# A change to a kernel

A Trainium2 kernel in Tile. Each change is traced through the code before it is run; then its result is given, and at the end why.

## The inputs

From the reference program:

~~~python
kernel_name = 'mk_flamingo_gated_d1_seqx_r4_4e5f4d'
~~~

The reference program's inputs, by name, type and shape:

~~~text
x: float32 [8, 256, 512]
ctx_2048: float32 [8, 256, 512]
mask_BxS2_bk0: bool [8, 256]
g_xattn: float32 [1]
g_ffn: float32 [1]
L0_ffn_w_router: float32 [8, 512]
L0_ffn_w_gate: float32 [8, 192, 512]
L0_ffn_w_up: float32 [8, 192, 512]
L0_ffn_w_down: float32 [8, 512, 192]
~~~

## The kernel

This version passes the check below.

~~~python
import math
from contextlib import ExitStack
import concourse.bass as bass
import concourse.tile as tile
from concourse import mybir
from concourse.masks import make_identity
from concourse._compat import with_exitstack
FP = mybir.dt.float32
I32 = mybir.dt.int32
U32 = mybir.dt.uint32
AF = mybir.ActivationFunctionType
ALU = mybir.AluOpType
AX = mybir.AxisListType
PSUM = bass.MemoryType.PSUM
DRAM = bass.MemoryType.DRAM
PE, DVE, ACT, POOL, SP = (getattr(mybir.EngineType, n) for n in ("PE", "DVE", "Activation", "Pool", "SP"))
P = 128
B, S, D, M = 8, 256, 512, 256
E, I = 8, 192
T = B * S
TT = S // P
NT = T // P
HC = D // P
MC = M // P
IH = I // 2
NQ = 2 * NT + E - 1
EPS = 1e-5
SC = 1.0 / math.sqrt(D)
BIG = 1e30
@with_exitstack
def gated_xattn_moe(ctx: ExitStack, tc: tile.TileContext, x, ctxn, ctxT, mask, g_x, g_f, wr, wgu, wd, out):
    nc = tc.nc
    const = ctx.enter_context(tc.tile_pool(name="const", bufs=1))
    wp = ctx.enter_context(tc.tile_pool(name="w", bufs=1))
    xp = ctx.enter_context(tc.tile_pool(name="x", bufs=NT))
    cp = ctx.enter_context(tc.tile_pool(name="ctx", bufs=3))
    wk = ctx.enter_context(tc.tile_pool(name="work", bufs=1))
    sm_ = ctx.enter_context(tc.tile_pool(name="small", bufs=4))
    rt = ctx.enter_context(tc.tile_pool(name="route", bufs=1))
    ps = ctx.enter_context(tc.tile_pool(name="ps", bufs=8, space=PSUM))
    dr = ctx.enter_context(tc.tile_pool(name="dr", bufs=1, space=DRAM))
    def row(shape, name):
        return wk.tile(shape, FP, tag="row", bufs=10, name=name)
    def half(shape, name):
        return wk.tile(shape, FP, tag="half", bufs=8, name=name)
    def bank(shape, name):
        return ps.tile(shape, FP, tag="ps", name=name)
    ident = const.tile([P, P], FP, name="ident")
    make_identity(nc, ident)
    ones = const.tile([P, P], FP, name="ones")
    nc.gpsimd.memset(ones, 1.0)
    below = const.tile([P, P], FP, name="below")
    nc.gpsimd.affine_select(out=below, in_=ones, pattern=[[1, P]], compare_op=ALU.is_gt, fill=0.0,
                            base=0, channel_multiplier=-1)
    col = const.tile([P, P], FP, name="col")
    nc.gpsimd.iota(col, pattern=[[1, P]], base=0, channel_multiplier=0, allow_small_or_imprecise_dtypes=True)
    tok = const.tile([P, NT], FP, name="tok")
    nc.gpsimd.iota(tok, pattern=[[P, NT]], base=0, channel_multiplier=1, allow_small_or_imprecise_dtypes=True)
    cnt = const.tile([P, NT], FP, name="cnt")
    nc.gpsimd.iota(cnt, pattern=[[P, NT]], base=0, channel_multiplier=0, allow_small_or_imprecise_dtypes=True)
    keep = const.tile([P, E, NT], FP, name="keep")
    nc.gpsimd.memset(keep, 1.0)
    nc.gpsimd.memset(keep[:, :, 0:1], 0.0)
    mhalf = const.tile([P, 1], FP, name="mhalf")
    nc.gpsimd.memset(mhalf, -0.5)
    xs, cs = [], []
    for b in range(B):
        for t in range(TT):
            xt = xp.tile([P, D], FP, tag="xt", name=f"x_{b}_{t}")
            xs.append(xt)
    def load_batch(b):
        for t in range(TT):
            r = b * S + t * P
            nc.sync.dma_start(out=xs[b * TT + t], in_=x[r:r + P, :])
        mk = cp.tile([P, M], mask.dtype, tag="mk", name=f"mk_{b}")
        nc.sync.dma_start(out=mk, in_=mask[b:b + 1, :].broadcast_to([P, M]))
        cT = cp.tile([P, HC, M], FP, tag="cT", name=f"cT_{b}")
        nc.sync.dma_start(out=cT, in_=ctxT[b])
        cn = cp.tile([P, MC, D], FP, tag="cn", name=f"cn_{b}")
        nc.sync.dma_start(out=cn, in_=ctxn[b].rearrange("(c p) d -> p c d", p=P))
        cs.append((mk, cT, cn))
    load_batch(0)
    gates = const.tile([P, 2], FP, name="gates")
    nc.sync.dma_start(out=gates[:, 0:1], in_=g_x.unsqueeze(0).broadcast_to([P, 1]))
    nc.sync.dma_start(out=gates[:, 1:2], in_=g_f.unsqueeze(0).broadcast_to([P, 1]))
    tg = const.tile([P, 2], FP, name="tg")
    nc.scalar.activation(tg, gates, AF.Tanh)
    hg = const.tile([P, 1], FP, name="hg")
    nc.vector.tensor_scalar(hg, tg[:, 1:2], 0.5, None, ALU.mult)
    wr_sb = wp.tile([P, HC, E], FP, name="wr_sb")
    nc.sync.dma_start(out=wr_sb, in_=wr)
    load_batch(1)
    load_batch(2)
    wgu_sb = wp.tile([P, HC, E * 2 * I], FP, name="wgu_sb")
    wd_sb = wp.tile([IH, 2, E * D], FP, name="wd_sb")
    def load_expert(e):
        nc.sync.dma_start(out=wgu_sb[:, :, e * 2 * I:(e + 1) * 2 * I], in_=wgu[:, :, e * 2 * I:(e + 1) * 2 * I])
        nc.sync.dma_start(out=wd_sb[:, :, e * D:(e + 1) * D], in_=wd[:, :, e * D:(e + 1) * D])
    xn_d = dr.tile([T, D], FP, name="xn_d")
    y_d = dr.tile([NQ * P, D], FP, name="y_d")
    lg = rt.tile([P, NT, E], FP, name="lg")
    mx = rt.tile([P, NT, 8], FP, name="mx")
    ix = rt.tile([P, NT, 8], U32, name="ix")
    KEEP = {}
    def stats(src, nm):
        st = sm_.tile([P, 6], FP, tag="st", name=f"st_{nm}")
        nc.vector.bn_stats(st, src)
        mv = sm_.tile([P, 2], FP, tag="mv", name=f"mv_{nm}")
        nc.vector.bn_aggr(mv, st)
        rs = sm_.tile([P, 1], FP, tag="rs", name=f"rs_{nm}")
        nc.vector.tensor_scalar(mv[:, 1:2], mv[:, 1:2], EPS, None, ALU.add)
        nc.gpsimd.tensor_tensor(rs, mv[:, 1:2], mhalf, ALU.pow)
        return mv, rs
    def turned(src, nm, n=P):
        pt = bank([P, HC, n], f"pt_{nm}")
        for c in range(HC):
            nc.tensor.transpose(pt[:, c, :], src[:, c * P:(c + 1) * P], ident)
        dst = wk.tile([P, HC, n], FP, tag="xT", bufs=4, name=f"xT_{nm}")
        nc.scalar.copy(dst, pt)
        return dst
    def batch_head(b):
        mk = cs[b][0]
        neg = half([P, M], f"neg_{b}")
        nc.vector.tensor_scalar(neg, mk, -1.0, BIG, ALU.add, ALU.mult)
        vg = sm_.tile([P, 1], FP, tag="vg", name=f"vg_{b}")
        nc.vector.tensor_reduce(vg, mk, AX.X, ALU.max)
        nc.vector.tensor_mul(vg, vg, tg[:, 0:1])
        KEEP["neg", b], KEEP["vg", b] = neg, vg
    def a_stats(i):
        KEEP["mva", i], KEEP["rsa", i] = stats(xs[i], f"a{i}")
    def a_norm(i):
        mv, rs = KEEP.pop(("mva", i)), KEEP.pop(("rsa", i))
        nb = sm_.tile([P, 1], FP, tag="nb", name=f"nb_{i}")
        nc.vector.scalar_tensor_tensor(nb, mv[:, 0:1], -1.0, rs, ALU.mult, ALU.mult)
        y = row([P, D], f"xa_{i}")
        nc.scalar.activation(y, xs[i], AF.Identity, bias=nb, scale=rs)
        KEEP["xa", i] = y
    def a_turn(i):
        KEEP["xaT", i] = turned(KEEP.pop(("xa", i)), f"a{i}")
    def a_scores(i):
        xT, cT = KEEP.pop(("xaT", i)), cs[i // TT][1]
        psc = bank([P, M], f"psc_{i}")
        for c in range(HC):
            nc.tensor.matmul(psc, lhsT=xT[:, c, :], rhs=cT[:, c, :], start=(c == 0), stop=(c == HC - 1))
        sc = half([P, M], f"sc_{i}")
        nmx = sm_.tile([P, 1], FP, tag="nmx", name=f"nmx_{i}")
        nc.vector.tensor_tensor_reduce(sc, psc, KEEP["neg", i // TT], -SC, BIG, ALU.add, ALU.min, nmx)
        pr = half([P, M], f"pr_{i}")
        den = sm_.tile([P, 1], FP, tag="den", name=f"den_{i}")
        nc.scalar.activation(pr, sc, AF.Exp, bias=nmx, scale=-1.0, accum_out=den)
        r = sm_.tile([P, 1], FP, tag="r", name=f"r_{i}")
        KEEP["pr", i], KEEP["r", i], KEEP["den", i] = pr, r, den
    def a_probs(i):
        pr = KEEP.pop(("pr", i))
        ppt = bank([P, MC, P], f"ppt_{i}")
        for c in range(MC):
            nc.tensor.transpose(ppt[:, c, :], pr[:, c * P:(c + 1) * P], ident)
        prT = half([P, MC, P], f"prT_{i}")
        nc.scalar.copy(prT, ppt)
        r, den = KEEP["r", i], KEEP.pop(("den", i))
        nc.vector.reciprocal(r, den)
        nc.vector.tensor_mul(r, r, KEEP["vg", i // TT])
        KEEP["prT", i] = prT
    def a_values(i):
        prT, cn = KEEP.pop(("prT", i)), cs[i // TT][2]
        pav = bank([P, D], f"pav_{i}")
        for c in range(MC):
            nc.tensor.matmul(pav, lhsT=prT[:, c, :], rhs=cn[:, c, :], start=(c == 0), stop=(c == MC - 1))
        nc.vector.scalar_tensor_tensor(xs[i], pav, KEEP.pop(("r", i)), xs[i], ALU.mult, ALU.add)
        KEEP["mvf", i], KEEP["rsf", i] = stats(xs[i], f"f{i}")
    def f_norm(i):
        mv, rs = KEEP.pop(("mvf", i)), KEEP.pop(("rsf", i))
        y = row([P, D], f"xf_{i}")
        nc.vector.tensor_scalar(y, xs[i], mv[:, 0:1], rs, ALU.subtract, ALU.mult)
        nc.gpsimd.dma_start(out=xn_d[i * P:(i + 1) * P, :], in_=y)
        KEEP["xf", i] = y
    def f_turn(i):
        KEEP["xfT", i] = turned(KEEP.pop(("xf", i)), f"f{i}")
    def f_logits(i):
        xT = KEEP.pop(("xfT", i))
        plg = bank([P, E], f"plg_{i}")
        for c in range(HC):
            nc.tensor.matmul(plg, lhsT=xT[:, c, :], rhs=wr_sb[:, c, :], start=(c == 0), stop=(c == HC - 1))
        nc.vector.tensor_copy(lg[:, i, :], plg)
        nc.vector.max(mx[:, i, :], lg[:, i, :])
        nc.vector.max_index(ix[:, i, :], mx[:, i, :], lg[:, i, :])
    def on(f, i):
        if 0 <= i < NT:
            f(i)
    with tc.manual_schedule(engines={PE, DVE, ACT, POOL, SP}):
        a_stats(0)
        batch_head(0)
        a_stats(1)
        a_norm(0)
        for s in range(NT + 5):
            on(a_stats, s + 2)
            on(a_turn, s)
            on(a_norm, s + 1)
            on(f_logits, s - 4)
            on(a_probs, s - 2)
            if s % TT == 0 and 0 < s < NT:
                batch_head(s // TT)
            on(a_scores, s - 1)
            on(a_values, s - 2)
            on(f_turn, s - 3)
            on(f_norm, s - 2)
            if s % TT == 1 and s // TT + 3 < B:
                load_batch(s // TT + 3)
            if 3 <= s < 3 + E:
                load_expert(s - 3)
    K2 = 2 * NT
    ixf = rt.tile([P, NT, 2], FP, name="ixf")
    nc.vector.tensor_copy(ixf, ix[:, :, 0:2])
    ex = rt.tile([P, NT], FP, name="ex")
    nc.vector.tensor_sub(ex, mx[:, :, 1], mx[:, :, 0])
    nc.scalar.activation(ex, ex, AF.Exp)
    w12 = rt.tile([P, 2, NT], FP, name="w12")
    one = rt.tile([P, NT], FP, name="one")
    nc.vector.tensor_scalar(one, ex, 1.0, None, ALU.add)
    nc.vector.reciprocal(one, one)
    nc.vector.tensor_scalar(w12[:, 0, :], one, hg, None, ALU.mult)
    nc.vector.tensor_mul(w12[:, 1, :], ex, w12[:, 0, :])
    m1 = rt.tile([P, E, NT], FP, name="m1")
    m2 = rt.tile([P, E, NT], FP, name="m2")
    both = rt.tile([P, E, NT], FP, name="both")
    ecol = col[:, 0:E].unsqueeze(2).broadcast_to([P, E, NT])
    for m, k in ((m1, 0), (m2, 1)):
        nc.vector.tensor_tensor(m, ecol, ixf[:, :, k].unsqueeze(1).broadcast_to([P, E, NT]), ALU.is_equal)
    nc.vector.tensor_add(both, m1, m2)
    ppx = bank([P, E, NT], "ppx")
    nc.tensor.matmul(ppx, lhsT=below, rhs=both, start=True, stop=True)
    ptt = bank([P, E, NT], "ptt")
    nc.tensor.matmul(ptt, lhsT=ones, rhs=both, start=True, stop=True)
    tot = rt.tile([P, E, NT], FP, name="tot")
    nc.vector.tensor_copy(tot, ptt)
    inc = rt.tile([P, E, NT], FP, name="inc")
    nc.vector.tensor_tensor_scan(inc.rearrange("p e t -> p (e t)"), keep.rearrange("p e t -> p (e t)"),
                                 tot.rearrange("p e t -> p (e t)"), 0.0, ALU.mult, ALU.add)
    rank = rt.tile([P, E, NT], FP, name="rank")
    nc.vector.tensor_sub(rank, inc, tot)
    nc.vector.tensor_add(rank, rank, ppx)
    more = rt.tile([P, E, NT], FP, name="more")
    nc.vector.tensor_tensor(more, inc[:, :, NT - 1:NT].broadcast_to([P, E, NT]),
                            cnt.unsqueeze(1).broadcast_to([P, E, NT]), ALU.is_gt)
    nti = rt.tile([P, E], FP, name="nti")
    nc.vector.tensor_reduce(nti, more, AX.X, ALU.add)
    end = rt.tile([P, E], FP, name="end")
    nc.vector.tensor_tensor_scan(end, ones[:, 0:E], nti, 0.0, ALU.mult, ALU.add)
    base = rt.tile([P, E], FP, name="base")
    nc.vector.tensor_sub(base, end, nti)
    nc.vector.scalar_tensor_tensor(rank, base.unsqueeze(2).broadcast_to([P, E, NT]), float(P), rank, ALU.mult, ALU.add)
    pos = rt.tile([P, 2, NT], FP, name="pos")
    for k, m in enumerate((m1, m2)):
        nc.vector.tensor_mul(m, m, rank)
        nc.vector.tensor_reduce(pos[:, k, :], m.rearrange("p e t -> p t e"), AX.X, ALU.add)
    posi = rt.tile([P, 2, NT], I32, name="posi")
    nc.vector.tensor_copy(posi, pos)
    qr_i = rt.tile([P, 2, K2], I32, name="qr_i")
    flat = posi.rearrange("p k t -> p (k t)")
    nc.vector.tensor_scalar(qr_i[:, 0, :], flat, 7, None, ALU.arith_shift_right)
    nc.vector.tensor_scalar(qr_i[:, 1, :], flat, P - 1, None, ALU.bitwise_and)
    qr = rt.tile([P, 2, K2], FP, name="qr")
    nc.vector.tensor_copy(qr, qr_i)
    later = rt.tile([1, NQ, E - 1], FP, name="later")
    nc.vector.tensor_tensor(later, col[0:1, 0:NQ].unsqueeze(2).broadcast_to([1, NQ, E - 1]),
                            end[0:1, 0:E - 1].unsqueeze(1).broadcast_to([1, NQ, E - 1]), ALU.is_ge)
    eq = rt.tile([1, NQ], FP, name="eq")
    nc.vector.tensor_reduce(eq, later, AX.X, ALU.add)
    eqi = rt.tile([1, NQ], I32, name="eqi")
    nc.vector.tensor_copy(eqi, eq)
    val = rt.tile([P, K2, 2, NQ], FP, name="val")
    at_q = rt.tile([P, K2, NQ], FP, name="at_q")
    nc.vector.tensor_tensor(at_q, col[:, 0:NQ].unsqueeze(1).broadcast_to([P, K2, NQ]),
                            qr[:, 0, :].unsqueeze(2).broadcast_to([P, K2, NQ]), ALU.is_equal)
    for k in range(2):
        nc.vector.tensor_tensor(val[:, k * NT:(k + 1) * NT, 0, :], at_q[:, k * NT:(k + 1) * NT, :],
                                tok.unsqueeze(2).broadcast_to([P, NT, NQ]), ALU.mult)
    nc.vector.tensor_tensor(val[:, :, 1, :], at_q,
                            w12.rearrange("p k t -> p (k t)").unsqueeze(2).broadcast_to([P, K2, NQ]), ALU.mult)
    plist = bank([P, 2 * NQ], "plist")
    CH = 8
    for c in range(K2 // CH):
        at_r = rt.tile([P, CH, P], FP, tag="at_r", bufs=2, name=f"at_r_{c}")
        nc.vector.tensor_tensor(at_r, col.unsqueeze(1).broadcast_to([P, CH, P]),
                                qr[:, 1, c * CH:(c + 1) * CH].unsqueeze(2).broadcast_to([P, CH, P]), ALU.is_equal)
        for j in range(CH):
            k = c * CH + j
            nc.tensor.matmul(plist, lhsT=at_r[:, j, :], rhs=val[:, k].rearrange("p a q -> p (a q)"),
                             start=(k == 0), stop=(k == K2 - 1))
    ids = rt.tile([P, NQ], U32, name="ids")
    nc.vector.tensor_copy(ids, plist[:, 0:NQ])
    wq = rt.tile([P, NQ], FP, name="wq")
    nc.vector.tensor_copy(wq, plist[:, NQ:2 * NQ])
    xgT, gu, hh = {}, {}, {}
    ex_q = {}
    def gather(q):
        xg = row([P, D], f"xg_{q}")
        nc.gpsimd.indirect_dma_start(out=xg, out_offset=None, in_=xn_d[:, :],
                                     in_offset=bass.IndirectOffsetOnAxis(ap=ids[:, q:q + 1], axis=0))
        return xg
    def turn(q):
        xgT[q] = turned(xg[q], f"g{q}")
    def gate_up(q):
        v = nc.values_load(eqi[0:1, q:q + 1], engines=[PE], min_val=0, max_val=E - 1,
                           skip_runtime_bounds_check_because="a sum of seven comparisons")
        ex_q[q] = v
        pgu = bank([P, 2 * I], f"pgu_{q}")
        for c in range(HC):
            nc.tensor.matmul(pgu, lhsT=xgT[q][:, c, :], rhs=wgu_sb[:, c, bass.ds(v * (2 * I), 2 * I)],
                             start=(c == 0), stop=(c == HC - 1))
        th = half([P, I], f"th_{q}")
        nc.scalar.activation(th, pgu[:, 0:I], AF.Tanh, scale=0.5)
        nc.vector.scalar_tensor_tensor(th, th, 1.0, pgu[:, 0:I], ALU.add, ALU.mult)
        h = half([P, I], f"h_{q}")
        nc.vector.tensor_mul(h, th, pgu[:, I:2 * I])
        hh[q] = h
    hTs = {}
    def flip(q):
        pht = bank([IH, 2, P], f"pht_{q}")
        for k in range(2):
            nc.tensor.transpose(pht[:, k, :], hh[q][:, k * IH:(k + 1) * IH], ident)
        hT = half([IH, 2, P], f"hT_{q}")
        nc.vector.tensor_copy(hT, pht)
        hTs[q] = hT
    def down(q):
        hT = hTs[q]
        py = bank([P, D], f"py_{q}")
        for k in range(2):
            nc.tensor.matmul(py, lhsT=hT[:, k, :], rhs=wd_sb[:, k, bass.ds(ex_q[q] * D, D)],
                             start=(k == 0), stop=(k == 1))
        y = row([P, D], f"y_{q}")
        nc.scalar.activation(y, py, AF.Copy, scale=wq[:, q:q + 1])
        nc.sync.dma_start(out=y_d[q * P:(q + 1) * P, :], in_=y)
    AHEAD = 4
    xg = [gather(q) for q in range(AHEAD)]
    with tc.manual_schedule(engines={PE, DVE, ACT, POOL}):
        turn(0)
        turn(1)
        for q in range(NQ + 2):
            if q + AHEAD < NQ:
                xg.append(gather(q + AHEAD))
            if q < NQ:
                gate_up(q)
            if 1 <= q <= NQ:
                flip(q - 1)
            if q + 2 < NQ:
                turn(q + 2)
            if q >= 2:
                down(q - 2)
    for g in range(NT):
        yy = []
        for k in range(2):
            yg = row([P, D], f"yg_{g}_{k}")
            nc.gpsimd.indirect_dma_start(out=yg, out_offset=None, in_=y_d[:, :],
                                         in_offset=bass.IndirectOffsetOnAxis(ap=posi[:, k, g:g + 1].bitcast(U32), axis=0))
            yy.append(yg)
        for yg in yy:
            nc.vector.tensor_add(xs[g], xs[g], yg)
        nc.sync.dma_start(out=out[g * P:(g + 1) * P, :], in_=xs[g])
def kernel(x, ctx_2048, mask_BxS2_bk0, g_xattn, g_ffn, L0_ffn_w_router, L0_ffn_w_gate, L0_ffn_w_up, L0_ffn_w_down):
    import numpy as np
    import concourse.bacc as bacc
    from concourse.bass_utils import run_bass_kernel_spmd
    x, ctxn, mask, g_x, g_f, wr, wg, wu, wd = (np.asarray(a) for a in (
        x, ctx_2048, mask_BxS2_bk0, g_xattn, g_ffn, L0_ffn_w_router, L0_ffn_w_gate, L0_ffn_w_up, L0_ffn_w_down))
    c = np.ascontiguousarray
    wgu = np.concatenate([wg, wu], axis=1)
    arrays = {
        "x": c(x.reshape(T, D)),
        "ctxn": c(ctxn),
        "ctxT": c(ctxn.reshape(B, M, HC, P).transpose(0, 3, 2, 1)),
        "mask": c(mask),
        "g_x": c(g_x),
        "g_f": c(g_f),
        "wr": c(wr.reshape(E, HC, P).transpose(2, 1, 0)),
        "wgu": c(wgu.reshape(E * 2 * I, HC, P).transpose(2, 1, 0)),
        "wd": c(wd.reshape(E, D, 2, IH).transpose(3, 2, 0, 1).reshape(IH, 2, E * D)),
    }
    nc = bacc.Bacc("TRN2", target_bir_lowering=False, num_devices=1)
    args = [nc.dram_tensor(k, a.shape, mybir.dt.from_np(a.dtype), kind="ExternalInput").ap() for k, a in arrays.items()]
    args.append(nc.dram_tensor("out", (T, D), FP, kind="ExternalOutput").ap())
    with tile.TileContext(nc) as tc:
        gated_xattn_moe(tc, *args)
    r = run_bass_kernel_spmd(nc, [arrays], core_ids=[0])
    return r.results[0]["out"].reshape(B, S, D)
~~~

## The check

Each version is built for the chip and then run in the instruction-level simulator with its race detector on. The run must end, and the outputs must be finite and agree with the reference within bounds. A version can fail by a data race, a semaphore race, a deadlock, NaN or inf, wrong values, a read of memory that it has not written, or a refusal by the build. The simulator fills memory that was never written with NaN and refuses most reads of bytes that still belong to an earlier tile. Tile gives a tile its slot at its first write; tiles of one tag take their slots in the order in which the code first writes them, while other ready work may be reordered; a deadlock over slots is found when the kernel is built.

## Change 1, to the kernel above

~~~diff
--- before.py
+++ after.py
@@ -23,7 +23,13 @@
 HC = D // P
 MC = M // P
 IH = I // 2
-NQ = 2 * NT + E - 1
+EJ = E + 1
+NL = 2 * EJ
+LT = T // P
+NQ = NT + E - 1
+Q2 = 32
+NS = Q2 + NQ
+N0 = NT + 3
 EPS = 1e-5
 SC = 1.0 / math.sqrt(D)
 BIG = 1e30
@@ -49,20 +55,34 @@
     make_identity(nc, ident)
     ones = const.tile([P, P], FP, name="ones")
     nc.gpsimd.memset(ones, 1.0)
+    mhalf = const.tile([P, 1], FP, name="mhalf")
+    nc.gpsimd.memset(mhalf, -0.5)
+    warm = const.tile([P, 1], FP, name="warm")
+    nc.scalar.activation(warm, mhalf, AF.Exp)
     below = const.tile([P, P], FP, name="below")
     nc.gpsimd.affine_select(out=below, in_=ones, pattern=[[1, P]], compare_op=ALU.is_gt, fill=0.0,
                             base=0, channel_multiplier=-1)
-    col = const.tile([P, P], FP, name="col")
-    nc.gpsimd.iota(col, pattern=[[1, P]], base=0, channel_multiplier=0, allow_small_or_imprecise_dtypes=True)
-    tok = const.tile([P, NT], FP, name="tok")
-    nc.gpsimd.iota(tok, pattern=[[P, NT]], base=0, channel_multiplier=1, allow_small_or_imprecise_dtypes=True)
-    cnt = const.tile([P, NT], FP, name="cnt")
-    nc.gpsimd.iota(cnt, pattern=[[P, NT]], base=0, channel_multiplier=0, allow_small_or_imprecise_dtypes=True)
-    keep = const.tile([P, E, NT], FP, name="keep")
+    rest = const.tile([P, P], FP, name="rest")
+    nc.gpsimd.affine_select(out=rest, in_=ones, pattern=[[-1, P]], compare_op=ALU.is_ge, fill=0.0,
+                            base=0, channel_multiplier=1)
+    ecol = const.tile([P, 2, EJ], FP, name="ecol")
+    nc.gpsimd.iota(ecol, pattern=[[0, 2], [1, EJ]], base=0, channel_multiplier=0, allow_small_or_imprecise_dtypes=True)
+    lbase = const.tile([1, NL], FP, name="lbase")
+    nc.gpsimd.iota(lbase, pattern=[[T, NL]], base=0, channel_multiplier=0, allow_small_or_imprecise_dtypes=True)
+    ltile = const.tile([P, NL], FP, name="ltile")
+    nc.gpsimd.iota(ltile, pattern=[[-LT, NL]], base=0, channel_multiplier=0, allow_small_or_imprecise_dtypes=True)
+    nc.gpsimd.tensor_scalar(ltile[:, E:EJ], ltile[:, E:EJ], float(Q2), None, ALU.add)
+    keep = const.tile([P, NL], FP, name="keep")
     nc.gpsimd.memset(keep, 1.0)
-    nc.gpsimd.memset(keep[:, :, 0:1], 0.0)
-    mhalf = const.tile([P, 1], FP, name="mhalf")
-    nc.gpsimd.memset(mhalf, -0.5)
+    nc.gpsimd.memset(keep[:, E:EJ], 0.0)
+    qv = const.tile([P, 1], FP, name="qv")
+    nc.gpsimd.iota(qv, pattern=[[0, 1]], base=0, channel_multiplier=1, allow_small_or_imprecise_dtypes=True)
+    iw = const.tile([P, NT, 2, 2], FP, name="iw")
+    nc.gpsimd.iota(iw[:, :, :, 0], pattern=[[P, NT], [0, 2]], base=0, channel_multiplier=1,
+                   allow_small_or_imprecise_dtypes=True)
+    none = const.tile([P, NL * LT, 2], FP, name="none")
+    nc.gpsimd.memset(none, 0.0)
+    nc.gpsimd.memset(none[:, :, 0:1], float(T))
     xs, cs = [], []
     for b in range(B):
         for t in range(TT):
@@ -84,9 +104,7 @@
     nc.sync.dma_start(out=gates[:, 0:1], in_=g_x.unsqueeze(0).broadcast_to([P, 1]))
     nc.sync.dma_start(out=gates[:, 1:2], in_=g_f.unsqueeze(0).broadcast_to([P, 1]))
     tg = const.tile([P, 2], FP, name="tg")
-    nc.scalar.activation(tg, gates, AF.Tanh)
     hg = const.tile([P, 1], FP, name="hg")
-    nc.vector.tensor_scalar(hg, tg[:, 1:2], 0.5, None, ALU.mult)
     wr_sb = wp.tile([P, HC, E], FP, name="wr_sb")
     nc.sync.dma_start(out=wr_sb, in_=wr)
     load_batch(1)
@@ -96,11 +114,17 @@
     def load_expert(e):
         nc.sync.dma_start(out=wgu_sb[:, :, e * 2 * I:(e + 1) * 2 * I], in_=wgu[:, :, e * 2 * I:(e + 1) * 2 * I])
         nc.sync.dma_start(out=wd_sb[:, :, e * D:(e + 1) * D], in_=wd[:, :, e * D:(e + 1) * D])
-    xn_d = dr.tile([T, D], FP, name="xn_d")
-    y_d = dr.tile([NQ * P, D], FP, name="y_d")
-    lg = rt.tile([P, NT, E], FP, name="lg")
+    xn_d = dr.tile([T + 1, D], FP, name="xn_d")
+    x2_d = dr.tile([T + 1, D], FP, name="x2_d")
+    acc_d = dr.tile([T + 1, D], FP, name="acc_d")
+    list_d = dr.tile([NL * T, 2], FP, name="list_d")
+    nc.gpsimd.dma_start(out=list_d.rearrange("(p r) c -> p r c", p=P), in_=none)
+    for d in (xn_d, x2_d, acc_d):
+        nc.gpsimd.dma_start(out=d[T:T + 1, :], in_=none[0:1].rearrange("p r c -> p (r c)")[:, 0:D])
     mx = rt.tile([P, NT, 8], FP, name="mx")
     ix = rt.tile([P, NT, 8], U32, name="ix")
+    rank = bank([P, NL], "rank")
+    nc.tensor.matmul(rank, lhsT=ones[0:1, :], rhs=lbase, start=True, stop=True)
     KEEP = {}
     def stats(src, nm):
         st = sm_.tile([P, 6], FP, tag="st", name=f"st_{nm}")
@@ -124,7 +148,6 @@
         nc.vector.tensor_scalar(neg, mk, -1.0, BIG, ALU.add, ALU.mult)
         vg = sm_.tile([P, 1], FP, tag="vg", name=f"vg_{b}")
         nc.vector.tensor_reduce(vg, mk, AX.X, ALU.max)
-        nc.vector.tensor_mul(vg, vg, tg[:, 0:1])
         KEEP["neg", b], KEEP["vg", b] = neg, vg
     def a_stats(i):
         KEEP["mva", i], KEEP["rsa", i] = stats(xs[i], f"a{i}")
@@ -159,7 +182,7 @@
         nc.scalar.copy(prT, ppt)
         r, den = KEEP["r", i], KEEP.pop(("den", i))
         nc.vector.reciprocal(r, den)
-        nc.vector.tensor_mul(r, r, KEEP["vg", i // TT])
+        nc.vector.tensor_scalar(r, r, KEEP["vg", i // TT], tg[:, 0:1], ALU.mult, ALU.mult)
         KEEP["prT", i] = prT
     def a_values(i):
         prT, cn = KEEP.pop(("prT", i)), cs[i // TT][2]
@@ -172,7 +195,8 @@
         mv, rs = KEEP.pop(("mvf", i)), KEEP.pop(("rsf", i))
         y = row([P, D], f"xf_{i}")
         nc.vector.tensor_scalar(y, xs[i], mv[:, 0:1], rs, ALU.subtract, ALU.mult)
-        nc.gpsimd.dma_start(out=xn_d[i * P:(i + 1) * P, :], in_=y)
+        nc.sync.dma_start(out=x2_d[i * P:(i + 1) * P, :], in_=xs[i])
+        nc.sync.dma_start(out=xn_d[i * P:(i + 1) * P, :], in_=y)
         KEEP["xf", i] = y
     def f_turn(i):
         KEEP["xfT", i] = turned(KEEP.pop(("xf", i)), f"f{i}")
@@ -181,9 +205,48 @@
         plg = bank([P, E], f"plg_{i}")
         for c in range(HC):
             nc.tensor.matmul(plg, lhsT=xT[:, c, :], rhs=wr_sb[:, c, :], start=(c == 0), stop=(c == HC - 1))
-        nc.vector.tensor_copy(lg[:, i, :], plg)
-        nc.vector.max(mx[:, i, :], lg[:, i, :])
-        nc.vector.max_index(ix[:, i, :], mx[:, i, :], lg[:, i, :])
+        KEEP["plg", i] = plg
+    def f_choose(i):
+        plg = KEEP.pop(("plg", i))
+        nc.vector.max(mx[:, i, :], plg)
+        nc.vector.max_index(ix[:, i, :], mx[:, i, :], plg)
+        m = sm_.tile([P, 2, EJ], FP, tag="m", name=f"m_{i}")
+        nc.vector.tensor_tensor(m, ecol, ix[:, i, 0:2].unsqueeze(2).broadcast_to([P, 2, EJ]), ALU.is_equal)
+        KEEP["m", i] = m
+        if i % TT == TT - 1:
+            weights(i - TT + 1, i + 1)
+    def weights(lo, hi):
+        n = hi - lo
+        d = sm_.tile([P, n], FP, tag="d", name=f"d_{lo}")
+        nc.vector.tensor_sub(d, mx[:, lo:hi, 1], mx[:, lo:hi, 0])
+        nc.scalar.activation(d, d, AF.Exp)
+        o = sm_.tile([P, n], FP, tag="o", name=f"o_{lo}")
+        nc.vector.tensor_scalar(o, d, 1.0, None, ALU.add)
+        nc.vector.reciprocal(o, o)
+        nc.vector.tensor_scalar(iw[:, lo:hi, 0, 1], o, hg, None, ALU.mult)
+        nc.vector.tensor_mul(iw[:, lo:hi, 1, 1], d, iw[:, lo:hi, 0, 1])
+    def f_rank(i):
+        m = KEEP["m", i].rearrange("p k e -> p (k e)")
+        nc.tensor.matmul(rank, lhsT=below, rhs=m, start=False, stop=True)
+        at = sm_.tile([P, 2, EJ], FP, tag="at", name=f"at_{i}")
+        nc.vector.tensor_mul(at, KEEP["m", i], rank.rearrange("p (k e) -> p k e", k=2))
+        pos = sm_.tile([P, 2], U32, tag="pos", name=f"pos_{i}")
+        with nc.allow_low_precision(reason="whole numbers under 2 ** 16"):
+            nc.vector.tensor_reduce(pos, at, AX.X, ALU.add)
+        nc.tensor.matmul(rank, lhsT=rest, rhs=KEEP.pop(("m", i)).rearrange("p k e -> p (k e)"), start=False, stop=True)
+        KEEP["pos", i] = pos
+    def f_list(i):
+        pos = KEEP.pop(("pos", i))
+        for k in range(2):
+            free(nc.gpsimd.indirect_dma_start(
+                out=list_d[:, :], out_offset=bass.IndirectOffsetOnAxis(ap=pos[:, k:k + 1], axis=0),
+                in_=iw[:, i, k, :], in_offset=None), "list")
+    spacer = const.tile([1, 1], FP, name="spacer")
+    def free(inst, group):
+        nc.gpsimd.memset(spacer, 0.0)
+        inst = inst.ins
+        tc.declare_no_dep(inst, group=group, reason="other rows")
+        tc.add_to_no_dep_group(group, inst)
     def on(f, i):
         if 0 <= i < NT:
             f(i)
@@ -192,171 +255,148 @@
         batch_head(0)
         a_stats(1)
         a_norm(0)
-        for s in range(NT + 5):
+        for s in range(NT + 6):
             on(a_stats, s + 2)
             on(a_turn, s)
             on(a_norm, s + 1)
+            if s == 1:
+                nc.scalar.activation(tg, gates, AF.Tanh)
+                nc.vector.tensor_scalar(hg, tg[:, 1:2], 0.5, None, ALU.mult)
             on(f_logits, s - 4)
+            on(f_rank, s - 5)
             on(a_probs, s - 2)
             if s % TT == 0 and 0 < s < NT:
                 batch_head(s // TT)
             on(a_scores, s - 1)
+            on(f_choose, s - 4)
             on(a_values, s - 2)
             on(f_turn, s - 3)
             on(f_norm, s - 2)
+            on(f_list, s - 5)
             if s % TT == 1 and s // TT + 3 < B:
                 load_batch(s // TT + 3)
             if 3 <= s < 3 + E:
                 load_expert(s - 3)
-    K2 = 2 * NT
-    ixf = rt.tile([P, NT, 2], FP, name="ixf")
-    nc.vector.tensor_copy(ixf, ix[:, :, 0:2])
-    ex = rt.tile([P, NT], FP, name="ex")
-    nc.vector.tensor_sub(ex, mx[:, :, 1], mx[:, :, 0])
-    nc.scalar.activation(ex, ex, AF.Exp)
-    w12 = rt.tile([P, 2, NT], FP, name="w12")
-    one = rt.tile([P, NT], FP, name="one")
-    nc.vector.tensor_scalar(one, ex, 1.0, None, ALU.add)
-    nc.vector.reciprocal(one, one)
-    nc.vector.tensor_scalar(w12[:, 0, :], one, hg, None, ALU.mult)
-    nc.vector.tensor_mul(w12[:, 1, :], ex, w12[:, 0, :])
-    m1 = rt.tile([P, E, NT], FP, name="m1")
-    m2 = rt.tile([P, E, NT], FP, name="m2")
-    both = rt.tile([P, E, NT], FP, name="both")
-    ecol = col[:, 0:E].unsqueeze(2).broadcast_to([P, E, NT])
-    for m, k in ((m1, 0), (m2, 1)):
-        nc.vector.tensor_tensor(m, ecol, ixf[:, :, k].unsqueeze(1).broadcast_to([P, E, NT]), ALU.is_equal)
-    nc.vector.tensor_add(both, m1, m2)
-    ppx = bank([P, E, NT], "ppx")
-    nc.tensor.matmul(ppx, lhsT=below, rhs=both, start=True, stop=True)
-    ptt = bank([P, E, NT], "ptt")
-    nc.tensor.matmul(ptt, lhsT=ones, rhs=both, start=True, stop=True)
-    tot = rt.tile([P, E, NT], FP, name="tot")
-    nc.vector.tensor_copy(tot, ptt)
-    inc = rt.tile([P, E, NT], FP, name="inc")
-    nc.vector.tensor_tensor_scan(inc.rearrange("p e t -> p (e t)"), keep.rearrange("p e t -> p (e t)"),
-                                 tot.rearrange("p e t -> p (e t)"), 0.0, ALU.mult, ALU.add)
-    rank = rt.tile([P, E, NT], FP, name="rank")
-    nc.vector.tensor_sub(rank, inc, tot)
-    nc.vector.tensor_add(rank, rank, ppx)
-    more = rt.tile([P, E, NT], FP, name="more")
-    nc.vector.tensor_tensor(more, inc[:, :, NT - 1:NT].broadcast_to([P, E, NT]),
-                            cnt.unsqueeze(1).broadcast_to([P, E, NT]), ALU.is_gt)
-    nti = rt.tile([P, E], FP, name="nti")
-    nc.vector.tensor_reduce(nti, more, AX.X, ALU.add)
-    end = rt.tile([P, E], FP, name="end")
-    nc.vector.tensor_tensor_scan(end, ones[:, 0:E], nti, 0.0, ALU.mult, ALU.add)
-    base = rt.tile([P, E], FP, name="base")
-    nc.vector.tensor_sub(base, end, nti)
-    nc.vector.scalar_tensor_tensor(rank, base.unsqueeze(2).broadcast_to([P, E, NT]), float(P), rank, ALU.mult, ALU.add)
-    pos = rt.tile([P, 2, NT], FP, name="pos")
-    for k, m in enumerate((m1, m2)):
-        nc.vector.tensor_mul(m, m, rank)
-        nc.vector.tensor_reduce(pos[:, k, :], m.rearrange("p e t -> p t e"), AX.X, ALU.add)
-    posi = rt.tile([P, 2, NT], I32, name="posi")
-    nc.vector.tensor_copy(posi, pos)
-    qr_i = rt.tile([P, 2, K2], I32, name="qr_i")
-    flat = posi.rearrange("p k t -> p (k t)")
-    nc.vector.tensor_scalar(qr_i[:, 0, :], flat, 7, None, ALU.arith_shift_right)
-    nc.vector.tensor_scalar(qr_i[:, 1, :], flat, P - 1, None, ALU.bitwise_and)
-    qr = rt.tile([P, 2, K2], FP, name="qr")
-    nc.vector.tensor_copy(qr, qr_i)
-    later = rt.tile([1, NQ, E - 1], FP, name="later")
-    nc.vector.tensor_tensor(later, col[0:1, 0:NQ].unsqueeze(2).broadcast_to([1, NQ, E - 1]),
-                            end[0:1, 0:E - 1].unsqueeze(1).broadcast_to([1, NQ, E - 1]), ALU.is_ge)
-    eq = rt.tile([1, NQ], FP, name="eq")
-    nc.vector.tensor_reduce(eq, later, AX.X, ALU.add)
-    eqi = rt.tile([1, NQ], I32, name="eqi")
-    nc.vector.tensor_copy(eqi, eq)
-    val = rt.tile([P, K2, 2, NQ], FP, name="val")
-    at_q = rt.tile([P, K2, NQ], FP, name="at_q")
-    nc.vector.tensor_tensor(at_q, col[:, 0:NQ].unsqueeze(1).broadcast_to([P, K2, NQ]),
-                            qr[:, 0, :].unsqueeze(2).broadcast_to([P, K2, NQ]), ALU.is_equal)
-    for k in range(2):
-        nc.vector.tensor_tensor(val[:, k * NT:(k + 1) * NT, 0, :], at_q[:, k * NT:(k + 1) * NT, :],
-                                tok.unsqueeze(2).broadcast_to([P, NT, NQ]), ALU.mult)
-    nc.vector.tensor_tensor(val[:, :, 1, :], at_q,
-                            w12.rearrange("p k t -> p (k t)").unsqueeze(2).broadcast_to([P, K2, NQ]), ALU.mult)
-    plist = bank([P, 2 * NQ], "plist")
-    CH = 8
-    for c in range(K2 // CH):
-        at_r = rt.tile([P, CH, P], FP, tag="at_r", bufs=2, name=f"at_r_{c}")
-        nc.vector.tensor_tensor(at_r, col.unsqueeze(1).broadcast_to([P, CH, P]),
-                                qr[:, 1, c * CH:(c + 1) * CH].unsqueeze(2).broadcast_to([P, CH, P]), ALU.is_equal)
-        for j in range(CH):
-            k = c * CH + j
-            nc.tensor.matmul(plist, lhsT=at_r[:, j, :], rhs=val[:, k].rearrange("p a q -> p (a q)"),
-                             start=(k == 0), stop=(k == K2 - 1))
-    ids = rt.tile([P, NQ], U32, name="ids")
-    nc.vector.tensor_copy(ids, plist[:, 0:NQ])
-    wq = rt.tile([P, NQ], FP, name="wq")
-    nc.vector.tensor_copy(wq, plist[:, NQ:2 * NQ])
-    xgT, gu, hh = {}, {}, {}
-    ex_q = {}
-    def gather(q):
-        xg = row([P, D], f"xg_{q}")
-        nc.gpsimd.indirect_dma_start(out=xg, out_offset=None, in_=xn_d[:, :],
+        u = rt.tile([P, NL], I32, name="u")
+        nc.vector.tensor_scalar(u, rank, float(P - 1), None, ALU.add)
+        nc.vector.tensor_scalar(u, u, 7, None, ALU.arith_shift_right)
+        nti = rt.tile([P, NL], FP, name="nti")
+        nc.vector.tensor_tensor(nti, u, ltile, ALU.add)
+        end = rt.tile([P, NL], FP, name="end")
+        nc.vector.tensor_tensor_scan(end, keep, nti, 0.0, ALU.mult, ALU.add)
+        past = rt.tile([P, NL - 1], FP, name="past")
+        nc.vector.tensor_scalar(past, end[:, 0:NL - 1], qv, None, ALU.is_le)
+        j = rt.tile([P, 1], FP, name="j")
+        nc.vector.tensor_reduce(j, past, AX.X, ALU.add)
+        begin = rt.tile([P, 1], FP, name="begin")
+        nc.vector.tensor_tensor_reduce(past, past, end[:, 0:NL - 1], 1.0, 0.0, ALU.mult, ALU.max, begin)
+        at = rt.tile([P, 1], FP, name="at")
+        nc.vector.tensor_scalar(at, j, float(LT), qv, ALU.mult, ALU.add)
+        src = rt.tile([P, 1], U32, name="src")
+        nc.vector.tensor_sub(src, at, begin)
+        lists = rt.tile([NS, P, 2], FP, name="lists")
+        nc.gpsimd.indirect_dma_start(out=lists.rearrange("q r c -> q (r c)"), out_offset=None,
+                                     in_=list_d.rearrange("(q r) c -> q (r c)", r=P),
+                                     in_offset=bass.IndirectOffsetOnAxis(ap=src[0:NS, :], axis=0))
+        pj = bank([1, NS], "pj")
+        nc.tensor.transpose(pj, j[0:NS, :], ident[0:NS, 0:NS])
+        eqi = rt.tile([1, NS], I32, name="eqi")
+        nc.vector.tensor_scalar(eqi[:, 0:Q2], pj[:, 0:Q2], float(E - 1), None, ALU.min)
+        nc.vector.tensor_scalar(eqi[:, Q2:NS], pj[:, Q2:NS], float(EJ), float(E - 1), ALU.subtract, ALU.min)
+        nt_i = rt.tile([1, 2], I32, name="nt_i")
+        nc.vector.tensor_copy(nt_i[:, 0:1], end[0:1, E - 1:E])
+        nc.vector.tensor_scalar(nt_i[:, 1:2], end[0:1, NL - 1:NL], float(Q2), None, ALU.subtract)
+        pid = bank([P, 2, NS], "pid")
+        for c in range(2):
+            nc.tensor.transpose(pid[:, c, :], lists[:, :, c], ident[0:NS, 0:NS])
+        ids = rt.tile([P, NS], U32, name="ids")
+        nc.vector.tensor_copy(ids, pid[:, 0, :])
+        wq = rt.tile([P, NS], FP, name="wq")
+        nc.vector.tensor_copy(wq, pid[:, 1, :])
+    def gather(src, q, name):
+        g = row([P, D], f"{name}_{q}")
+        nc.gpsimd.indirect_dma_start(out=g, out_offset=None, in_=src[:, :],
                                      in_offset=bass.IndirectOffsetOnAxis(ap=ids[:, q:q + 1], axis=0))
-        return xg
+        KEEP[name, q] = g
+    def scatter(dst, q, z, group):
+        free(nc.gpsimd.indirect_dma_start(out=dst, out_offset=bass.IndirectOffsetOnAxis(ap=ids[:, q:q + 1], axis=0),
+                                          in_=z, in_offset=None, bounds_check=T - 1, oob_is_err=False), group)
     def turn(q):
-        xgT[q] = turned(xg[q], f"g{q}")
+        KEEP["xgT", q] = turned(KEEP.pop(("xg", q)), f"g{q}")
     def gate_up(q):
         v = nc.values_load(eqi[0:1, q:q + 1], engines=[PE], min_val=0, max_val=E - 1,
-                           skip_runtime_bounds_check_because="a sum of seven comparisons")
-        ex_q[q] = v
+                           skip_runtime_bounds_check_because="a count of comparisons, at most E - 1")
+        KEEP["v", q] = v
+        xgT = KEEP.pop(("xgT", q))
         pgu = bank([P, 2 * I], f"pgu_{q}")
         for c in range(HC):
-            nc.tensor.matmul(pgu, lhsT=xgT[q][:, c, :], rhs=wgu_sb[:, c, bass.ds(v * (2 * I), 2 * I)],
+            nc.tensor.matmul(pgu, lhsT=xgT[:, c, :], rhs=wgu_sb[:, c, bass.ds(v * (2 * I), 2 * I)],
                              start=(c == 0), stop=(c == HC - 1))
         th = half([P, I], f"th_{q}")
         nc.scalar.activation(th, pgu[:, 0:I], AF.Tanh, scale=0.5)
         nc.vector.scalar_tensor_tensor(th, th, 1.0, pgu[:, 0:I], ALU.add, ALU.mult)
         h = half([P, I], f"h_{q}")
         nc.vector.tensor_mul(h, th, pgu[:, I:2 * I])
-        hh[q] = h
-    hTs = {}
+        KEEP["h", q] = h
     def flip(q):
+        h = KEEP.pop(("h", q))
         pht = bank([IH, 2, P], f"pht_{q}")
         for k in range(2):
-            nc.tensor.transpose(pht[:, k, :], hh[q][:, k * IH:(k + 1) * IH], ident)
+            nc.tensor.transpose(pht[:, k, :], h[:, k * IH:(k + 1) * IH], ident)
         hT = half([IH, 2, P], f"hT_{q}")
         nc.vector.tensor_copy(hT, pht)
-        hTs[q] = hT
+        KEEP["hT", q] = hT
     def down(q):
-        hT = hTs[q]
+        hT, v = KEEP.pop(("hT", q)), KEEP.pop(("v", q))
         py = bank([P, D], f"py_{q}")
         for k in range(2):
-            nc.tensor.matmul(py, lhsT=hT[:, k, :], rhs=wd_sb[:, k, bass.ds(ex_q[q] * D, D)],
+            nc.tensor.matmul(py, lhsT=hT[:, k, :], rhs=wd_sb[:, k, bass.ds(v * D, D)],
                              start=(k == 0), stop=(k == 1))
-        y = row([P, D], f"y_{q}")
-        nc.scalar.activation(y, py, AF.Copy, scale=wq[:, q:q + 1])
-        nc.sync.dma_start(out=y_d[q * P:(q + 1) * P, :], in_=y)
-    AHEAD = 4
-    xg = [gather(q) for q in range(AHEAD)]
-    with tc.manual_schedule(engines={PE, DVE, ACT, POOL}):
-        turn(0)
-        turn(1)
-        for q in range(NQ + 2):
-            if q + AHEAD < NQ:
-                xg.append(gather(q + AHEAD))
-            if q < NQ:
-                gate_up(q)
-            if 1 <= q <= NQ:
-                flip(q - 1)
-            if q + 2 < NQ:
-                turn(q + 2)
-            if q >= 2:
-                down(q - 2)
-    for g in range(NT):
-        yy = []
-        for k in range(2):
-            yg = row([P, D], f"yg_{g}_{k}")
-            nc.gpsimd.indirect_dma_start(out=yg, out_offset=None, in_=y_d[:, :],
-                                         in_offset=bass.IndirectOffsetOnAxis(ap=posi[:, k, g:g + 1].bitcast(U32), axis=0))
-            yy.append(yg)
-        for yg in yy:
-            nc.vector.tensor_add(xs[g], xs[g], yg)
-        nc.sync.dma_start(out=out[g * P:(g + 1) * P, :], in_=xs[g])
+        if q < Q2:
+            x2 = KEEP.pop(("x2", q))
+            nc.vector.scalar_tensor_tensor(x2, py, wq[:, q:q + 1], x2, ALU.mult, ALU.add)
+            scatter(acc_d[:, :], q, x2, "acc")
+        else:
+            y = row([P, D], f"y_{q}")
+            nc.scalar.activation(y, py, AF.Copy, scale=wq[:, q:q + 1])
+            KEEP["y", q] = y
+    def add(q):
+        y, a = KEEP.pop(("y", q)), KEEP.pop(("acc", q))
+        nc.vector.tensor_add(y, y, a)
+        scatter(out, q, y, "out")
+    AHEAD, LAG = 4, 4
+    def run(qs, side=None, after=None):
+        n = len(qs)
+        def at(f, s, *more):
+            if 0 <= s < n:
+                f(*more[:1], qs[s], *more[1:]) if more else f(qs[s])
+        for s in range(min(AHEAD, n)):
+            at(gather, s, xn_d, "xg")
+        for s in range(min(2, n)):
+            at(turn, s)
+        for s in range(n + LAG):
+            at(gather, s + AHEAD, xn_d, "xg")
+            if s < n and qs[s] < Q2:
+                at(gather, s, x2_d, "x2")
+            at(gate_up, s)
+            at(flip, s - 1)
+            at(turn, s + 2)
+            at(down, s - 2)
+            if side and s >= 2 and s - 2 < n and qs[s - 2] == after:
+                side()
+            if 0 <= s - 3 < n and qs[s - 3] >= Q2:
+                at(gather, s - 3, acc_d, "acc")
+            if 0 <= s - LAG < n and qs[s - LAG] >= Q2:
+                at(add, s - LAG)
+    def more_tiles(k):
+        if N0 < NQ:
+            v = nc.values_load(nt_i[0:1, k:k + 1], engines=[PE, DVE, ACT, POOL, SP], min_val=0, max_val=NQ,
+                               skip_runtime_bounds_check_because="tiles that the lists fill")
+            with tc.If(v > N0):
+                run(range(k * Q2 + N0, k * Q2 + NQ))
+    with tc.manual_schedule(engines={PE, DVE, ACT, POOL, SP}):
+        run([*range(N0), *range(Q2, Q2 + N0)], lambda: more_tiles(0), N0 - 1)
+        more_tiles(1)
 def kernel(x, ctx_2048, mask_BxS2_bk0, g_xattn, g_ffn, L0_ffn_w_router, L0_ffn_w_gate, L0_ffn_w_up, L0_ffn_w_down):
     import numpy as np
     import concourse.bacc as bacc
~~~

### Trace

1. The diff in order.
   - Constants: `EJ=9`, `NL=18`, `LT=16`, `NQ=23`, `Q2=32`, `NS=55`, `N0=19`.
   - New const tiles: `rest`, `ecol`, `lbase`, `ltile`, `keep [P,18]`, `qv`, `iw`, `none`, `warm`, `spacer`.
   - `tg`/`hg` are computed at `s == 1`; `vg` loses its multiply and `a_probs` takes `tg` as a second scalar.
   - DRAM: `xn_d`, `x2_d`, `acc_d` of 2049 rows, and `list_d [36864,2]`.
   - PSUM: `rank` holds one of the 8 banks through the first phase.
   - `f_norm` stores on the sync queue; `f_choose`, `weights`, `f_rank`, `f_list` are new.
   - The routing block is replaced by `u`, `end`, `src`, `lists`, `eqi`, `ids`, `wq`.
   - The expert phase becomes `run`, with `tc.If` around the tiles from `N0` on.

2. Is `rank` accumulated correctly? `matmul(rank, lhsT=ones[0:1, :], rhs=lbase, start=True...)` gives column j the value 2048j on all 128 partitions and sets its bits. Later matmuls use `start=False`, so by the Trainium skill's PSUM rule they add. `below[p,j]` is 1 for j-p>0 and `rest[p,j]` is 1 for p-j>=0; together they are all ones. For tile 0 DVE reads base plus earlier tokens of the tile, then `rest` completes the tile count. Another tile's start flag clears only its own bank. The largest value is below 36864, exact in fp32. This holds.

3. DVE reads `rank` between two PE writes. These accesses go through one tile, so RAW and WAR are tracked; `stop=True` ends each write. `tensor_mul(at, KEEP["m", i], rank...)` has one PSUM input. `max_index` has `mx` in SBUF and `plg` in PSUM, also one. Legal.

4. Definition order. `f_rank(i)` runs at s=i+5 and `f_choose(i)` at s=i+4, so `m` exists. `f_list(0)` at s=5 needs tile 0's weight, which `weights(0,2)` writes in `f_choose(1)` at s=5; `on(f_choose, s - 4)` stands before `on(f_list, s - 5)`. For i=15, `f_choose` is at s=19, rank and list at s=20, and the range ends at s=21. `tg` is written at s=1, before `a_probs(0)` reads it at s=2. `hg` is first read at s=5.

5. List writes. Position is (9k+e)·2048 plus a unique count, so no two scattered rows coincide. Column E has `m`=0 in both halves. `none` is 18·16=288 rows per partition, 128·288=36864 rows, filling `list_d` with id 2048 and weight 0. That fill is not in group "list", so the scatters keep their dependency on it. Whether the tracker keeps every scatter before the later gather is inside `declare_no_dep`, which is not printed.

6. Tile arithmetic. `u` = 16j + ceil(count/128); `ltile` = -16j, with 32 added at column 8. The scan gives end[0..7] cumulative; `keep[8]`=0 makes end[8]=32; then 32 plus the second cumulative. The worst cumulative is 16+7=23, at most NQ. For q=31: j=8, begin=end[7]>=16, src=128+15 at most, an empty list. For q=32: j is at least 9 and begin 32, src=16j. For q=54 past the end: j=17, src<=272+6. All are below 288. `eqi` is min(j,7) and min(j-9,7), within 0..7.

7. `tensor_tensor_reduce(past, past, ..., 1.0, 0.0, mult, max, begin)` follows the argument order used by the scores. `j` is reduced before `past` is overwritten. `lists` is 55 partitions by 1024 bytes; transposes yield [128,55] twice, 440 bytes of a bank. `pj` is [1,55]. Fits.

8. Padding rows. Id 2048 reads row T of `xn_d`, `x2_d` and `acc_d`; each is initialised by `d[T:T+1, :]` from 512 finite values out of 576. Its results are scaled by weight 0, and `bounds_check=T - 1, oob_is_err=False` drops the scatter. Nothing unwritten is read.

9. Is every `acc_d` row written before its read? Each token is once in the first lists, tiles 0..end[7]-1. Tiles 0..18 always run; 19..22 run when end[7]>19. The If is entered at s=20, and the first `acc` gather is at s-3=19, s=22. The gather is outside the scatters' group, so RAW stands. Second lists cover `out` once per token; tiles 51..54 are conditional on nt_i[1]=end[17]-32. The result is x2 plus both weighted outputs, with 0.5·tanh in `hg`: the same mathematics.

10. Slot deadlock in phase one? Seven banks are left beside `rank`. A step allocates pt, plg, ppt, psc, pav, pt. `plg` waits for `f_choose`, with only ppt and psc opened between; DVE's earlier work needs neither a later bank nor a later PE step. SP now carries the `xf` stores: `load_batch(3)` at s=1 waits for `cn_0`, freed by `a_values(1)` at s=3. Until then only `xf_0` and a couple of `xa` rows are pending, against 10 slots. `load_batch(4)` at s=3 waits for `a_values(3)` at s=5, with `xf_2` and perhaps `xf_3` behind it. No cycle.

11. Slots in phase two. Steady state: xg about 4, x2 about 3, or y 3 and acc 2: at most 9 of 10. At the If (s=20) the outer holds xg 23 and 24, xgT 21 and 22, h 20, hT 19, no open bank. Inner rows: four xg first gives 6; later 2+2+3=7. Inner xT 0 and 1 fill the four slots; `turn(2)` needs `gate_up(0)`'s release, which precedes it on PE. Half slots: 2+5 of 8. No deadlock shows.

12. Scatters within "acc" and "out" are unordered, but in-range ids are unique within each half. `x2` slots are reused by other instructions outside the group, so the source WAR remains. The `spacer` memset touches its own tile. SBUF shrinks, as `val`, `at_q`, `at_r` go.

13. Weighing: no step yields a certain fault. The riskiest new access is the gather of `acc_d` after group-free scatters, some conditional; uniqueness of list entries and the place of `side()` before `at(gather, s - 3, acc_d, "acc")` close it, leaving the unseen dependency grouping as the remaining doubt. The forecast is a pass.

Verdict before the run: it passes the check (chance of passing: 77 in 100).

### Result

The version deadlocked.

~~~text
DeadlockException: Deadlock detected!
Tile xT_g19_2573 (needed by I-2551, BassTileConditionalBlock from kernel.py::395) is waiting for a slot of tag 'xT' of pool 'work' (bufs=4); only 2 of that tag's slots are held (by xT_g34_2497, xT_g35_2534), but this control-flow block can't start until as many are free as its body uses.
If the tiles on a line above must be live at the same time, raise bufs= for their tag or give some of them another tag.
  line 422, in kernel: with tile.TileContext(nc) as tc:
~~~

## Trying a fix

The message says the conditional block needs `xT_g19`, but cannot start until tag `xT` has as many free slots as its body uses; `xT_g34` and `xT_g35` hold 2 of 4. At s=20, `at(turn, s + 2)` has made tile 35. `side()` then opens the If, whose `run` turns tiles 19 to 22: four `xT` tiles. `gate_up` of 34 and 35 stands after the block, so neither side can advance. The change's `side` call set this off. A repair by raising the counts supplies held plus body slots: 2+4=6 for `xT`. Tag `half` likely has the same fault: h of 33 and hT of 32 are held, and the body makes 12 tiles, so 14. `row` has 2+8=10 already. Raising the counts keeps the merged pipeline, which draining would break.

~~~diff
--- before.py
+++ after.py
@@ -49,5 +49,5 @@
         return wk.tile(shape, FP, tag="row", bufs=10, name=name)
     def half(shape, name):
-        return wk.tile(shape, FP, tag="half", bufs=8, name=name)
+        return wk.tile(shape, FP, tag="half", bufs=14, name=name)
     def bank(shape, name):
         return ps.tile(shape, FP, tag="ps", name=name)
@@ -140,5 +140,5 @@
         for c in range(HC):
             nc.tensor.transpose(pt[:, c, :], src[:, c * P:(c + 1) * P], ident)
-        dst = wk.tile([P, HC, n], FP, tag="xT", bufs=4, name=f"xT_{nm}")
+        dst = wk.tile([P, HC, n], FP, tag="xT", bufs=6, name=f"xT_{nm}")
         nc.scalar.copy(dst, pt)
         return dst
~~~

Six `xT` and fourteen `half` slots cover the held tiles plus every tile of the block's body, and `row` fits exactly at ten. The PSUM banks of earlier steps are all freed by work before the block, and the last block starts after a drained `run`. The added 10 KiB per partition is less than `val`, `at_q` and `at_r` gave back. The remaining risk is a fault hidden so far, such as the ordering of grouped scatters around the If. Chance of passing: 75 in 100.

The patched version stopped with an error in the simulator.

~~~text
RuntimeError: I-479: start=False matmul into rank_172 outside an open accumulation group in that PSUM bank (none started, already stopped, or the data belongs to another group): missing start=True?
~~~

### A second try, on top of the first

The run shows the first fault gone: the build ended, and a second fault that it hid now stops the simulator. The message names a `start=False` matmul into `rank`, the tile printed as `rank_172`. Change 1 writes `lbase` there with `start=True, stop=True`, which closes the group. Each `f_rank` matmul then has `start=False, stop=True`, so none finds an open group; I-479 is likely the first, for tile 0. Step 2 counted only the written-bits. A repair can open and close a group before every DVE read. Keeping one group open would have DVE read partial sums in it. Instead `seen` keeps the bases in row 0 and sums the masks of earlier tiles in SBUF. Each tile's group is then `ones` by `seen` plus `below` by `m`, and one last matmul gives the totals.

~~~diff
--- before.py
+++ after.py
@@ -63,11 +63,9 @@
     nc.gpsimd.affine_select(out=below, in_=ones, pattern=[[1, P]], compare_op=ALU.is_gt, fill=0.0,
                             base=0, channel_multiplier=-1)
-    rest = const.tile([P, P], FP, name="rest")
-    nc.gpsimd.affine_select(out=rest, in_=ones, pattern=[[-1, P]], compare_op=ALU.is_ge, fill=0.0,
-                            base=0, channel_multiplier=1)
     ecol = const.tile([P, 2, EJ], FP, name="ecol")
     nc.gpsimd.iota(ecol, pattern=[[0, 2], [1, EJ]], base=0, channel_multiplier=0, allow_small_or_imprecise_dtypes=True)
-    lbase = const.tile([1, NL], FP, name="lbase")
-    nc.gpsimd.iota(lbase, pattern=[[T, NL]], base=0, channel_multiplier=0, allow_small_or_imprecise_dtypes=True)
+    seen = const.tile([P, NL], FP, name="seen")
+    nc.gpsimd.memset(seen, 0.0)
+    nc.gpsimd.iota(seen[0:1, :], pattern=[[T, NL]], base=0, channel_multiplier=0, allow_small_or_imprecise_dtypes=True)
     ltile = const.tile([P, NL], FP, name="ltile")
     nc.gpsimd.iota(ltile, pattern=[[-LT, NL]], base=0, channel_multiplier=0, allow_small_or_imprecise_dtypes=True)
@@ -125,5 +123,4 @@
     ix = rt.tile([P, NT, 8], U32, name="ix")
     rank = bank([P, NL], "rank")
-    nc.tensor.matmul(rank, lhsT=ones[0:1, :], rhs=lbase, start=True, stop=True)
     KEEP = {}
     def stats(src, nm):
@@ -228,4 +225,5 @@
     def f_rank(i):
         m = KEEP["m", i].rearrange("p k e -> p (k e)")
+        nc.tensor.matmul(rank, lhsT=ones, rhs=seen, start=True, stop=False)
         nc.tensor.matmul(rank, lhsT=below, rhs=m, start=False, stop=True)
         at = sm_.tile([P, 2, EJ], FP, tag="at", name=f"at_{i}")
@@ -234,5 +232,5 @@
         with nc.allow_low_precision(reason="whole numbers under 2 ** 16"):
             nc.vector.tensor_reduce(pos, at, AX.X, ALU.add)
-        nc.tensor.matmul(rank, lhsT=rest, rhs=KEEP.pop(("m", i)).rearrange("p k e -> p (k e)"), start=False, stop=True)
+        nc.vector.tensor_add(seen, seen, KEEP.pop(("m", i)).rearrange("p k e -> p (k e)"))
         KEEP["pos", i] = pos
     def f_list(i):
@@ -278,4 +276,5 @@
             if 3 <= s < 3 + E:
                 load_expert(s - 3)
+        nc.tensor.matmul(rank, lhsT=ones, rhs=seen, start=True, stop=True)
         u = rt.tile([P, NL], I32, name="u")
         nc.vector.tensor_scalar(u, rank, float(P - 1), None, ALU.add)
~~~

Every `start=False` matmul into `rank` now directly follows one that opened the group, and DVE reads only closed groups. Column sums of `seen` are 2048j plus earlier counts, all whole and under 36864, hence exact in fp32. The tracker orders the `seen` update between two tiles' matmuls, with no cycle, and no bank or large tile is added. Later code has not yet run in the simulator, so the grouped scatters and conditional tiles remain the main risk. Chance of passing: 66 in 100.

The patched version passed the check.

The pass confirms that the patched version builds and agrees with the reference; it was not run on a chip. The two patches remove both faults that the check reported; the second one serves only the check's own rule on groups. Together they keep the merged pipeline, but give up the running sum in PSUM for a DVE add per tile and use 10 KiB more per partition for slots. No run kept `half` at 8 with `xT` at 6, so the need for more `half` slots is not shown. The first try counted the body's tiles as slots, which is an upper bound: the body also makes 16 tiles of tag `ps` for 8 banks, and the build ended. So 6 and 14 are enough, but they are not shown to be the least that works. That I-479 is tile 0's matmul was a guess.

## Why change 1 failed

The deciding rule for the slots stands in the first message: an If starts only when all the slots that its body uses, other than those that its tiles already hold, are free together. Before the change no `tc.If` stood in the pipeline, so each `xT` slot could be taken as the previous reader released it.

The second fault has another rule. In the simulator, a `start=False` matmul written like these needs a group in its bank that was opened with `start=True` and not yet stopped. `stop=True` closes the group, although the written-bits stay set. By the Trainium skill's PSUM page, on the chip the bits alone decide whether a matmul adds, and `last_mm` has no observable effect; so this second rule is the check's own. Before the change `ppx` and `ptt` each had one matmul with `start=True, stop=True`, and every longer sum opened on its first matmul and stopped on its last, so no matmul added to a closed group.

On a chip. The build stops while the instructions are being ordered, so no program exists and nothing reaches a chip.

The trace in hindsight. Step 11 went wrong. It had the right state, "xgT 21 and 22" held, and wrote "Inner xT 0 and 1 fill the four slots; `turn(2)` needs `gate_up(0)`'s release". That assumes slots are taken and released one by one across the entry to the If. Tile schedules an If as one discrete unit, so the whole use of the body counts at entry. The row figures, "gives 6" and "7", and the half count, "2+5 of 8", are running peaks too.

Step 2 is right about the written-bits, but it stopped there. The `stop=True` on the first matmul into `rank` was in plain sight, as was the `start=False` on those that followed. Step 3 even noted that "`stop=True` ends each write", without asking which matmul opens the next group. Step 13 therefore looked for the risk in `acc_d` instead.

To carry over. When a `tc.If` is placed in the middle of a software pipeline, add for each tag the slots held across its entry by tiles that its body does not use to all the slots its body uses, as the block starts only when the latter, other than those that its tiles already hold, are free together; a running peak inside the body is not enough. For a sum kept in PSUM by matmuls written like these, also check that each `start=False` matmul falls in a group that is still open: for them, written-bits alone do not satisfy the simulator.
